# Transformer layer with parallel grouped-query attention and top-two routed expert feed-forward

A Trainium2 kernel in raw Bass, and a series of changes to it. Each change is traced through the code, then its result is given.

The kernel normalises `x` half a sequence at a time, projects and rotates queries and keys, stores them as high and low parts in `q_hl` and `k_st`, and routes each token to two experts. Expert slots then run as a pipeline over TensorE, ScalarE and VectorE, with rows loaded from `rows_in` and results stored to `rows_out` through two alternating buffers. Attention runs over `G = B * KV` groups of two query halves: TensorE scores into `mx_ps` for the row maxima and into `st_ps` for the exponentials, and `values` accumulates into `o_ps`, which VectorE normalises and GpSimd copies into `attn_t`. A last loop projects each tile with `wo_s`, adds it to `xs`, into which GpSimd has mixed the expert outputs, and stores it. Every engine has its own instruction stream, and counting semaphores order all traffic between them.

## The inputs

The reference program's inputs, by name, type and shape:

~~~text
L0_attn_x: float32 [2, 1024, 256]
L0_attn_W_q: float32 [256, 256]
L0_attn_W_k: float32 [256, 64]
L0_attn_W_v: float32 [256, 64]
L0_attn_W_o: float32 [256, 256]
L0_ffn_Wr: float32 [256, 8]
L0_ffn_Wg: float32 [8, 256, 256]
L0_ffn_Wu: float32 [8, 256, 256]
L0_ffn_Wd: float32 [8, 256, 256]
~~~

## The kernel

This version passes the check below. Parts that the changes do not touch are left out, as marked.

~~~python
import math
from contextlib import ExitStack
import numpy as np
import concourse.bass as bass
from concourse import mybir
F32 = mybir.dt.float32
F32R = mybir.dt.float32r
I32 = mybir.dt.int32
U32 = mybir.dt.uint32
ALU = mybir.AluOpType
ACT = mybir.ActivationFunctionType
X_AXIS = mybir.AxisListType.X
P = 128
HD = 16
LN_EPS = 1e-5
CLAMP = 7.0
FAR = 3.0e38
def build(nc, x, w_q, w_k, w_v, w_o, w_r, w_g, w_u, w_d, cos_t, sin_t, out):
    B, S, D = x.shape
    C = D // P
    NH = w_q.shape[1] // HD
    KV = w_k.shape[1] // HD
    R = NH // KV
    E, _, F = w_g.shape
    NT = B * S // P
    ST_T = S // P
    G = B * KV
    HALF = S // 2
    KT = S // P
    QT = HALF // P
    TB = 4
    STACK = 4 * HD
    AUG = STACK + 2
    SLOTS = 2 * NT + E
    NA = R * QT * 2
# ... lines 36 to 39 left out
    q_hl = nc.dram_tensor("q_hl", [B, NH, 2 * HD, S], F32, kind="Internal").ap()
    k_st = nc.dram_tensor("k_st", [B, KV, STACK, S], F32, kind="Internal").ap()
    rows_in = nc.dram_tensor("rows_in", [SLOTS * P, D], F32, kind="Internal").ap()
    rows_out = nc.dram_tensor("rows_out", [SLOTS * P, D], F32, kind="Internal").ap()
    with ExitStack() as ctx:
        def sb(name, shape, dt=F32):
            return ctx.enter_context(nc.sbuf_tensor(name, shape, dt))
        def sem(name):
            return ctx.enter_context(nc.semaphore(name))
# ... lines 49 to 99 left out
        def in_spare(n, width):
            return spare[:, n * width:(n + 1) * width]
# ... lines 102 to 111 left out
        qb = [sb(f"qb{h}", [AUG, R, HALF], F32R) for h in range(2)]
        ka = [sb(f"ka{p}", [STACK, S], F32R) for p in range(2)]
        kb = [sb(f"kb{p}", [AUG, S], F32R) for p in range(2)]
        v_st = [sb(f"v_st{p}", [P, KT, 32]) for p in range(2)]
        mx = sb("mx", [P, R * QT, 2])
        neg_mx = sb("neg_mx", [P, R * QT])
        m_hi = [sb(f"m_hi{h}", [R * QT, P], F32R) for h in range(2)]
        m_lo = [sb(f"m_lo{h}", [R * QT, P], F32R) for h in range(2)]
        rden = sb("rden", [P, HALF // 32])
        y_got = [rope_a[0][:, k * D:(k + 1) * D] for k in range(2)]
        fin = [rope_a[1][:, k * D:(k + 1) * D] for k in range(2)]
        attn_c = [rope_b[i][:, :].rearrange("p (k n) -> p k n", k=KV) for i in range(2)]
        bank = [ctx.enter_context(nc.psum_tensor(f"bank{i}", [P, 1024], F32)) for i in range(4)]
        def half_bank(i):
            return bank[i // 2][:, 512 * (i % 2):512 * (i % 2) + 512]
# ... lines 127 to 136 left out
        mx_ps = [half_bank(4), half_bank(5)]
        o_ps = half_bank(6)
        mt_ps = half_bank(7)
        wo_ps = [half_bank(0), half_bank(1)]
# ... lines 141 to 144 left out
        rows_zeroed = sem("rows_zeroed")
        pool_made = sem("pool_made")
        vec_made = sem("vec_made")
        dve_ln = sem("dve_ln")
# ... lines 149 to 190 left out
        mx_scored = sem("mx_scored")
        mx_taken = sem("mx_taken")
        neg_mx_ready = sem("neg_mx_ready")
        mt_ready = sem("mt_ready")
        m_hi_ready = sem("m_hi_ready")
        m_ready = sem("m_ready")
        st_ready = sem("st_ready")
        exp_done = sem("exp_done")
        products_done = sem("products_done")
        o_free = sem("o_free")
        norm = sem("norm")
        attn_ready = sem("attn_ready")
        o_t_free = sem("o_t_free")
        y_gathered = sem("y_gathered")
        mix = sem("mix")
        mixed = sem("mixed")
        attn_copied = sem("attn_copied")
        wo_ready = sem("wo_ready")
        fin_ready = sem("fin_ready")
        stored = [sem(f"stored{i}") for i in range(2)]
        block = ctx.enter_context(nc.Block())
        @block.sync
        def _(sp):
            def load_x(b, h):
                t0 = b * ST_T + h * TB
                sp.dma_start(xs[:, t0:t0 + TB, :], xt[:, t0:t0 + TB, :]).then_inc(x_loaded[h], 16)
            load_x(0, 0)
            load_x(0, 1)
            for b in range(1, B):
                for h in range(2):
                    sp.wait_ge(x_loaded[h], 16 * b)
                    load_x(b, h)
            with sp.Fori(0, E) as e:
                for c in range(C):
                    sp.dma_start(wgu[:, e, c, 0:F], w_g[e, c * P:(c + 1) * P, :]).then_inc(experts_loaded, 16)
                    sp.dma_start(wgu[:, e, c, F:2 * F], w_u[e, c * P:(c + 1) * P, :]).then_inc(experts_loaded, 16)
                    sp.dma_start(wdn[:, e, c, :], w_d[e, c * P:(c + 1) * P, :]).then_inc(experts_loaded, 16)
            for b in range(B):
                for h in range(2):
                    n = 6 * b + 3 * h
                    cols = slice(h * HALF, (h + 1) * HALF)
                    for m in range(2):
                        sp.wait_ge(lo_ready, n + m + 1)
                        q_rows = q_hl[b, 8 * m:8 * m + 8, :, cols].rearrange("n (s d) q -> s n d q", s=2)
                        sp.dma_start(q_rows[0], rope_hi[m][:, :].bitcast(F32)).then_inc(qk_stored[m], 16)
                        sp.dma_start(q_rows[1], rope_lo[m][:, :].bitcast(F32)).then_inc(qk_stored[m], 16)
                    sp.wait_ge(lo_ready, n + 3)
# ... lines 238 to 240 left out
            def load_rows(t, i):
                sp.dma_start(rows[i][:, :], rows_in[bass.ts(t, P), :]).then_inc(rows_loaded[i], 16)
            def store_rows(t, i):
                sp.wait_ge(y_copied, t + 1)
                sp.dma_start(rows_out[bass.ts(t, P), :], y_s[i][:, :]).then_inc(y_stored[i], 16)
            sp.wait_ge(scattered, 16 * 2 * NT)
            load_rows(0, 0)
            load_rows(1, 1)
            with sp.Fori(0, SLOTS // 2 - 1) as j:
                for i in range(2):
                    sp.wait_ge(xt_ready, 2 * j + i + 1)
                    load_rows(2 * j + i + 2, i)
                    store_rows(2 * j + i, i)
            for i in range(2):
                store_rows(SLOTS - 2 + i, i)
            def load_q(dst, done, g, h):
                b, kv = g // KV, g % KV
                src = q_hl[b].rearrange("(r k) d q -> k d r q", k=KV)[kv][:, :, h * HALF:(h + 1) * HALF]
                for j in range(2):
                    sp.dma_start(dst[h][2 * HD * j:2 * HD * (j + 1), :, :].bitcast(F32), src).then_inc(done[h], 16)
            def load_k(dst, done, g, p):
                sp.dma_start(dst[p][0:STACK, :].bitcast(F32), k_st[g // KV, g % KV]).then_inc(done[p], 16)
            def load_m(h):
                for row, part in ((STACK, m_hi), (STACK + 1, m_lo)):
                    sp.dma_start(qb[h][row:row + 1, :, :].rearrange("o r (t c) -> o (r t) c", c=P).bitcast(F32),
                                 part[h][:, :].bitcast(F32)).then_inc(qb_loaded[h], 16)
# ... lines 267 to 271 left out
            load_k(ka, ka_loaded, 1, 1)
            load_k(kb, kb_loaded, 0, 0)
            for h in range(2):
                load_q(qb, qb_loaded, 0, h)
                sp.wait_ge(mx_scored, NA * (h + 1))
                load_q(qa, qa_loaded, 1, h)
                sp.wait_ge(m_ready, h + 1)
                load_m(h)
            def period(g, p, last):
                if not last:
                    sp.wait_ge(mx_scored, 2 * NA * (g + 1))
                    load_k(ka, ka_loaded, g + 2, p)
                sp.wait_ge(st_ready, 2 * KT * 2 * g + 1)
                load_k(kb, kb_loaded, g + 1, 1 - p)
                for h in range(2):
                    u = 2 * g + h
                    if not last:
                        sp.wait_ge(mx_scored, NA * (u + 3))
                        load_q(qa, qa_loaded, g + 2, h)
                    sp.wait_ge(st_ready, 2 * KT * (u + 1))
                    load_q(qb, qb_loaded, g + 1, h)
                    sp.wait_ge(m_ready, u + 3)
                    load_m(h)
            with sp.Fori(0, G // 2 - 1) as j:
                for p in range(2):
                    period(2 * j + p, p, False)
            period(G - 2, 0, True)
            def store(t, i):
                sp.wait_ge(fin_ready, t + 1)
                sp.dma_start(out_t[:, t, :], fin[i][:, :]).then_inc(stored[i], 16)
            with sp.Fori(0, NT // 2) as j:
                for i in range(2):
                    store(2 * j + i, i)
            for i in range(2):
                sp.wait_ge(stored[i], 16 * NT // 2)
        @block.gpsimd
        def _(pool):
            pool.memset(zeros[:, :], 0.0).then_inc(pool_made, 1)
            pool.memset(ident[:, :], 0.0).then_inc(pool_made, 1)
            pool.memset(earlier[:, :], 1.0).then_inc(pool_made, 1)
            pool.memset(ones[:, :], 1.0).then_inc(pool_made, 1)
            pool.wait_ge(pool_made, 4)
            pool.affine_select(out=ident[:, :], in_=ident[:, :], compare_op=ALU.not_equal, fill=1.0,
                               base=0, pattern=[[-1, P]], channel_multiplier=1).then_inc(pool_made, 1)
            pool.affine_select(out=earlier[:, :], in_=earlier[:, :], compare_op=ALU.is_gt, fill=0.0,
                               base=0, pattern=[[1, P]], channel_multiplier=-1).then_inc(pool_made, 1)
            pool.memset(eps[:, :], LN_EPS).then_inc(pool_made, 1)
            pool.iota(expert_no[:, :, :], pattern=[[0, 2 * NT], [1, E]], base=0, channel_multiplier=0,
                      allow_small_or_imprecise_dtypes=True).then_inc(pool_made, 1)
            pool.iota(limit[:, :, :], pattern=[[0, E], [P, NT]], base=0, channel_multiplier=0,
                      allow_small_or_imprecise_dtypes=True).then_inc(pool_made, 1)
            pool.iota(slot_no[:, :, :], pattern=[[1, SLOTS], [0, E]], base=0, channel_multiplier=0,
                      allow_small_or_imprecise_dtypes=True).then_inc(pool_made, 1)
            for p in range(2):
                pool.memset(v_st[p][:, :, HD + 1:], 0.0).then_inc(pool_made, 1)
                pool.memset(v_st[p][:, :, HD:HD + 1], 1.0).then_inc(pool_made, 1)
            pool.sem_inc(o_t_free, 2)
            pool.memset(wo_s[:, :, :], 0.0).then_inc(pool_made, 1)
            for b in range(B):
                for h in range(2):
                    k = 2 * b + h
                    pool.wait_ge(xn_ready, k + 1)
                    pool.tensor_copy(xn[:, bass.ds(b * ST_T + h * TB, TB), :], xn_st[h][:, :, :]).then_inc(xn_kept, 1)
                    for m in range(3):
                        rows_m = (P, P, KV * HD)[m]
                        pool.wait_ge(swapped, 3 * k + m + 1)
                        pool.tensor_tensor(rope_b[m][0:rows_m, :], rope_b[m][0:rows_m, :],
                                           sin_s[0:rows_m, h * HALF:(h + 1) * HALF], ALU.mult).then_inc(sin_done, 1)
            pool.wait_ge(places_ready, 1)
            pool.wait_ge(xn_kept, 2 * B)
# ... lines 342 to 346 left out
            def stage_v(g, p):
                pool.tensor_copy(v_st[p][:, :, 0:HD],
                                 v_all[:, (g // KV) * ST_T:(g // KV + 1) * ST_T, (g % KV) * HD:(g % KV + 1) * HD]).then_inc(v_staged, 1)
# ... lines 350 to 353 left out
            for i in range(2):
                pool.wait_ge(y_stored[i], 16 * SLOTS // 2)
            def mix_tile(t):
                for k in range(2):
# ... lines 358 to 368 left out
                pool.tensor_tensor(xs[:, t, :], xs[:, t, :], y_got[0][:, :], ALU.add).then_inc(mix, 1)
                pool.wait_ge(mix, 4 * t + 4)
            for g in range(G):
                for t in range(g * NT // G, (g + 1) * NT // G):
                    mix_tile(t)
                for h in range(2):
                    u = 2 * g + h
                    pool.wait_ge(attn_ready, u + 1)
                    q0 = (g // KV) * S + h * HALF
                    pool.tensor_copy(attn_t[:, g % KV, q0:q0 + HALF], o_t[h]).then_inc(o_t_free, 1)
                if g < G - 2:
                    pool.wait_ge(products_done, 2 * KT * (g + 1))
                    stage_v(g + 2, g % 2)
            pool.engine_nop().then_inc(mixed, 1) if False else None
        @block.scalar
        def _(act):
            for c in range(C):
                rows_c = slice(c * P, (c + 1) * P)
                act.dma_start(wqk[:, c, 0:NH * HD], w_q[rows_c, :]).then_inc(small_loaded, 16)
                act.dma_start(wqk[:, c, NH * HD:], w_k[rows_c, :]).then_inc(small_loaded, 16)
                act.dma_start(wvr[:, c, 0:KV * HD], w_v[rows_c, :]).then_inc(small_loaded, 16)
                act.dma_start(wvr[:, c, KV * HD:], w_r[rows_c, :]).then_inc(small_loaded, 16)
            act.dma_start(cos_s[:, :], cos_t).then_inc(small_loaded, 16)
            act.dma_start(sin_s[:, :], sin_t).then_inc(small_loaded, 16)
            act.wait_ge(pool_made, 15)
            for r in range(R):
                act.dma_start(wo_s[32 * r:32 * r + HD, :, :],
                              w_o.rearrange("(r k d) n -> r d k n", r=R, d=HD)[r]).then_inc(wo_loaded, 16)
            act.dma_start(rows_in.rearrange("(t p) d -> p t d", p=P),
                          zeros[:, :].unsqueeze(1).to_broadcast([P, SLOTS, D])).then_inc(rows_zeroed, 16)
            for b in range(B):
                for h in range(2):
                    k = 2 * b + h
                    act.wait_ge(stats_ready, k + 1)
                    act.activation(std[h][:, :], mean_var[h][:, :, 1], ACT.Sqrt, bias=eps[:, 0:1]).then_inc(std_ready, 1)
                    for c in range(C):
                        act.wait_ge(tr_ready, C * k + c + 1)
                        act.activation(xn_t[h][:, c, :], tr_ps[c], ACT.Copy).then_inc(xn_t_ready, 1)
                    for m in range(3):
                        rows_m = (P, P, KV * HD)[m]
# ... lines 409 to 417 left out
            act.activation(gate_t[:, 1, :], gate_t[:, 0, :], ACT.Exp).then_inc(gate_exp, 1)
            def expert(t, i, first, last):
                if not first:
                    act.wait_ge(ht_ready, t)
                    act.activation(act_t[1 - i][:, :, :].rearrange("p c n -> p (c n)"), ht_ps[1 - i][:, 0:F],
                                   ACT.Copy).then_inc(act_t_ready, 1)
                if not last:
                    act.wait_ge(xt_ready, t + 2)
                    act.activation(rows_t[1 - i][:, :, :].rearrange("p c n -> p (c n)"), xt_ps[1 - i][:, 0:D],
                                   ACT.Copy).then_inc(rows_t_ready, 1)
                act.wait_ge(gu_ready, t + 1)
                act.activation(act_g[i][:, :], gu_ps[i][:, 0:F], ACT.Silu).then_inc(silu_ready, 1)
            act.wait_ge(xt_ready, 1)
            act.activation(rows_t[0][:, :, :].rearrange("p c n -> p (c n)"), xt_ps[0][:, 0:D],
                           ACT.Copy).then_inc(rows_t_ready, 1)
            expert(0, 0, True, False)
            expert(1, 1, False, False)
            with act.Fori(1, SLOTS // 2 - 1) as j:
                for i in range(2):
                    expert(2 * j + i, i, False, False)
            expert(SLOTS - 2, 0, False, False)
            expert(SLOTS - 1, 1, False, True)
            act.wait_ge(ht_ready, SLOTS)
            act.activation(act_t[1][:, :, :].rearrange("p c n -> p (c n)"), ht_ps[1][:, 0:F],
                           ACT.Copy).then_inc(act_t_ready, 1)
            def exps(u, first=False):
                for kt in range(KT):
                    s = KT * u + kt
                    if not first or kt >= 2:
                        act.wait_ge(products_done, s - 1)
                    for j in range(2):
                        act.wait_ge(st_ready, 2 * s + j + 1)
                        act.activation(probs[kt % 2][:, 2 * j:2 * j + 2, :].rearrange("p r q -> p (r q)"),
                                       st_ps[j][:, :], ACT.Exp, scale=1.0 / math.sqrt(HD)).then_inc(exp_done, 1)
            exps(0, True)
            with act.Fori(1, 2 * G) as u:
                exps(u)
            act.wait_ge(o_t_free, 2 * G + 2)
            def copy_attn(j, first=False):
                for i in range(2):
                    t = 2 * j + i
                    if not first:
                        act.wait_ge(wo_ready, t - 1)
                    act.activation(attn_c[i][:, :, :], attn_t[:, :, bass.ts(t, P)], ACT.Copy).then_inc(attn_copied, 1)
            copy_attn(0, True)
            with act.Fori(1, NT // 2) as j:
                copy_attn(j)
        @block.vector
        def _(dve):
            dve.sem_inc(o_free, 1)
            for p in range(2):
                nc.vector.memset(kb[p][STACK:AUG, :].bitcast(F32), 1.0).then_inc(vec_made, 1)
            for b in range(B):
                for h in range(2):
                    k = 2 * b + h
                    t0 = b * ST_T + h * TB
                    N_LN = 3
                    dve.wait_ge(x_loaded[h], 16 * (b + 1))
                    for j in range(TB):
                        last = nc.vector.bn_stats(stats[h][:, j, :], xs[:, t0 + j, :])
                    last.then_inc(dve_ln, 1)
                    dve.wait_ge(dve_ln, N_LN * k + 1)
                    for j in range(TB):
                        last = nc.vector.bn_aggr(mean_var[h][:, j, :], stats[h][:, j, :])
                    last.then_inc(stats_ready, 1)
                    dve.wait_ge(std_ready, k + 1)
                    nc.vector.reciprocal(rstd[h][:, :], std[h][:, :]).then_inc(dve_ln, 1)
                    dve.wait_ge(dve_ln, N_LN * k + 2)
                    dve.wait_ge(stats_ready, k + 1)
                    dve.wait_ge(xn_kept, k - h)
                    dve.wait_ge(tr_ready, C * (k - h))
                    for j in range(TB):
                        last = nc.vector.tensor_scalar(xn_st[h][:, j, :], xs[:, t0 + j, :], mean_var[h][:, j, 0:1],
                                                       rstd[h][:, j:j + 1], ALU.subtract, ALU.mult)
                    last.then_inc(xn_ready, 1)
                    nc.vector.engine_nop().then_inc(dve_ln, 1)
                    dve.wait_ge(vr_ready, k + 1)
                    vr = vr_ps[:, 0:TB * (KV * HD + E)].rearrange("p (t n) -> p t n", t=TB)
# ... lines 496 to 503 left out
                    for m in range(3):
                        rows_m = (P, P, KV * HD)[m]
                        dve.wait_ge(swapped, 3 * k + m + 1)
                        nc.vector.tensor_tensor(rope_a[m][0:rows_m, :], rope_a[m][0:rows_m, :],
                                                cos_s[0:rows_m, h * HALF:(h + 1) * HALF], ALU.mult).then_inc(cos_done, 1)
                    for m in range(3):
                        rows_m = (P, P, KV * HD)[m]
# ... lines 511 to 521 left out
            def link(ins):
                ins.then_inc(route, 1)
                n_route[0] += 1
                dve.wait_ge(route, n_route[0])
            dve.wait_ge(vr_taken, 4 * B)
            numbers = expert_no[:, 0:NT, :]
            def pick(lg, k):
                link(nc.vector.tensor_reduce(top[:, k, :], lg[:, :, :], X_AXIS, ALU.max))
                link(nc.vector.tensor_tensor(cand[:, :, :], lg[:, :, :],
                                             top[:, k, :].unsqueeze(2).to_broadcast([P, NT, E]), ALU.is_ge))
                link(nc.vector.scalar_tensor_tensor(cand[:, :, :], cand[:, :, :], -float(E), numbers,
                                                    ALU.mult, ALU.add))
                link(nc.vector.tensor_reduce(choice[:, k, :], cand[:, :, :], X_AXIS, ALU.min))
                link(nc.vector.tensor_scalar(choice[:, k, :], choice[:, k, :], float(E), None, ALU.add))
                link(nc.vector.tensor_tensor(onehot[:, k, :, :], numbers,
                                             choice[:, k, :].unsqueeze(2).to_broadcast([P, NT, E]), ALU.is_equal))
# ... lines 538 to 540 left out
            pick(logits2, 1)
            nc.vector.engine_nop().then_inc(choices_ready, 1)
            nc.vector.tensor_tensor(gate_t[:, 0, :], top[:, 1, :], top[:, 0, :], ALU.subtract).then_inc(diff_ready, 1)
            flat = "p t e -> p (t e)"
# ... lines 545 to 564 left out
            ends = cum[csrc]
            link(nc.vector.tensor_tensor(slot_ge[:, :, :], ends[:, :].unsqueeze(1).to_broadcast([P, SLOTS, E]),
                                         slot_no[:, :, :], ALU.is_le))
            link(nc.vector.reduce_sum(slot_e[:, :], slot_ge[:, :, :], axis=X_AXIS))
# ... lines 569 to 583 left out
            nc.vector.tensor_tensor(gate[:, 1, :], gate_t[:, 1, :], gate[:, 0, :], ALU.mult).then_inc(gates_ready, 1)
            def expert(t, i):
                dve.wait_ge(silu_ready, t + 1)
                nc.vector.tensor_scalar(act_g[i][:, :], act_g[i][:, :], CLAMP, -CLAMP, ALU.min, ALU.max).then_inc(clip_done, 1)
                dve.wait_ge(clip_done, t + 1)
                nc.vector.tensor_tensor(act_h[i][:, :], gu_ps[i][:, F:2 * F], act_g[i][:, :], ALU.mult).then_inc(act_ready, 1)
            def take_y(t, i, reused):
                dve.wait_ge(y_ready, t + 1)
                if reused is not None:
                    dve.wait_ge(y_stored[i], reused)
                nc.vector.tensor_copy(y_s[i][:, :], y_ps[i][:, 0:D]).then_inc(y_copied, 1)
            expert(0, 0)
            expert(1, 1)
            take_y(0, 0, None)
            expert(2, 0)
            take_y(1, 1, None)
            expert(3, 1)
            take_y(2, 0, 16)
            with dve.Fori(2, SLOTS // 2) as j:
                expert(2 * j, 0)
                take_y(2 * j - 1, 1, 16 * (j - 1))
                expert(2 * j + 1, 1)
                take_y(2 * j, 0, 16 * j)
            take_y(SLOTS - 1, 1, 16 * (SLOTS // 2 - 1))
            def maxima(v, h, n0):
                for a in range(NA):
                    dve.wait_ge(mx_scored, n0 + a + 1)
                    nc.vector.reduce_max(mx[:, a // 2, a % 2:a % 2 + 1], mx_ps[a % 2], axis=X_AXIS).then_inc(mx_taken, 1)
                dve.wait_ge(mx_taken, n0 + NA)
                nc.vector.tensor_reduce(neg_mx[:, :], mx[:, :, :], X_AXIS, ALU.max, negate=True).then_inc(neg_mx_ready, 1)
            def split_maxima(v, h, loaded):
                dve.wait_ge(mt_ready, v + 1)
                if loaded is not None:
                    dve.wait_ge(qb_loaded[h], loaded)
                nc.vector.tensor_copy(m_hi[h][:, :], mt_ps[0:R * QT, 0:P]).then_inc(m_hi_ready, 1)
                dve.wait_ge(m_hi_ready, v + 1)
                nc.vector.tensor_tensor(m_lo[h][:, :], mt_ps[0:R * QT, 0:P], m_hi[h][:, :].bitcast(F32),
                                        ALU.subtract).then_inc(m_ready, 1)
            def normalise(u, h):
                dve.wait_ge(products_done, KT * (u + 1))
                nc.vector.transpose(o_q[:, :], o_ps).then_inc(o_free, 1)
                dve.wait_ge(o_free, u + 2)
                o_b = o_q[:, :].rearrange("p (n d) -> p n d", d=32)
                n_b = o_n[:, :].rearrange("p (n d) -> p n d", d=32)
                nc.vector.reciprocal(rden[:, :], o_b[:, :, HD]).then_inc(norm, 1)
                dve.wait_ge(norm, 2 * u + 1)
                nc.vector.tensor_tensor(n_b[:, :, :], o_b[:, :, :],
                                        rden[:, :].unsqueeze(2).to_broadcast([P, HALF // 32, 32]), ALU.mult).then_inc(norm, 1)
                dve.wait_ge(norm, 2 * u + 2)
                dve.wait_ge(o_t_free, u + 1)
                nc.vector.transpose(o_t[h], o_n[:, :]).then_inc(attn_ready, 1)
            for h in range(2):
                maxima(h, h, NA * h)
                split_maxima(h, h, None)
            with dve.Fori(0, G - 1) as g:
                for h in range(2):
                    u = 2 * g + h
                    maxima(u + 2, h, NA * (u + 2))
                    split_maxima(u + 2, h, 64 * (g + 1))
                    normalise(u, h)
            for h in range(2):
                normalise(2 * G - 2 + h, h)
            dve.wait_ge(mix, 4 * NT)
            def finish(j, first=False):
                for i in range(2):
                    t = 2 * j + i
                    dve.wait_ge(wo_ready, t + 1)
                    if not first:
                        dve.wait_ge(stored[i], 16 * j)
                    nc.vector.tensor_tensor(fin[i][:, :], wo_ps[i][:, 0:D], xs[:, t, :], ALU.add).then_inc(fin_ready, 1)
            finish(0, True)
            with dve.Fori(1, NT // 2) as j:
                finish(j)
        @block.tensor
        def _(pe):
            mm = nc.tensor.matmul
            pe.wait_ge(pool_made, 15)
            pe.wait_ge(small_loaded, 16 * (4 * C + 2))
            for b in range(B):
                for h in range(2):
                    k = 2 * b + h
                    pe.wait_ge(xn_ready, k + 1)
# ... lines 666 to 673 left out
                    NV = KV * HD + E
# ... lines 675 to 687 left out
            hot = onehot[:, :, :, :].rearrange("p k t e -> p (k t e)")
            mm(rank_ps[:, 0:2 * NT * E], earlier[:, :], hot, start=True, stop=True)
            mm(total_ps[:, 0:2 * NT * E], ones[:, :], hot, start=True, stop=True).then_inc(counts_ready, 1)
            def to_columns(t, i):
                for c in range(C):
                    last = nc.tensor.transpose(xt_ps[i][:, c * P:(c + 1) * P], rows[i][:, c * P:(c + 1) * P], ident[:, :])
                last.then_inc(xt_ready, 1)
            def gate_up(t, i):
                e = pe.value_load(slot_ei[0:1, bass.ds(t, 1)], min_val=0, max_val=E - 1)
                pe.wait_ge(rows_t_ready, t + 1)
                for c in range(C):
                    last = mm(gu_ps[i][:, :], rows_t[i][:, c, :], wgu[:, e, c, :], start=(c == 0), stop=(c == C - 1))
                last.then_inc(gu_ready, 1)
            def act_columns(t, i):
                pe.wait_ge(act_ready, t + 1)
                for c in range(C):
                    last = nc.tensor.transpose(ht_ps[i][:, c * P:(c + 1) * P], act_h[i][:, c * P:(c + 1) * P], ident[:, :])
                last.then_inc(ht_ready, 1)
            def down(t, i, reused):
                e = pe.value_load(slot_ei[0:1, bass.ds(t, 1)], min_val=0, max_val=E - 1)
                if reused:
                    pe.wait_ge(y_copied, t - 1)
                pe.wait_ge(act_t_ready, t + 1)
                for c in range(C):
                    last = mm(y_ps[i][:, 0:D], act_t[i][:, c, :], wdn[:, e, c, :], start=(c == 0), stop=(c == C - 1))
                last.then_inc(y_ready, 1)
            def expert(t, i, first, last, old=True):
                gate_up(t, i)
                if not first:
                    act_columns(t - 1, 1 - i)
                if not last:
                    pe.wait_ge(rows_loaded[1 - i], 16 * ((t + 1) // 2 + 1) if isinstance(t, int) else old)
                    to_columns(t + 1, 1 - i)
                if not first:
                    down(t - 1, 1 - i, not isinstance(t, int) or t >= 3)
            pe.wait_ge(places_ready, 1)
            pe.wait_ge(experts_loaded, 16 * 3 * C * E)
            pe.wait_ge(rows_loaded[0], 16)
            to_columns(0, 0)
            expert(0, 0, True, False)
            expert(1, 1, False, False)
            expert(2, 0, False, False)
            expert(3, 1, False, False)
            with pe.Fori(2, SLOTS // 2 - 1) as j:
                expert(2 * j, 0, False, False, 16 * (j + 1))
                expert(2 * j + 1, 1, False, False, 16 * (j + 2))
            expert(SLOTS - 2, 0, False, False)
            expert(SLOTS - 1, 1, False, True)
            act_columns(SLOTS - 1, 1)
            down(SLOTS - 1, 1, True)
            def score_max(h, p, a, n0):
                r, qt, kh = a // (2 * QT), a // 2 % QT, a % 2
                pe.wait_ge(mx_taken, n0 + a - 1)
                mm(mx_ps[a % 2], qa[h][:, r, qt * P:(qt + 1) * P], ka[p][:, kh * HALF:(kh + 1) * HALF],
                   start=True, stop=True).then_inc(mx_scored, 1)
            def turn_maxima(v):
                pe.wait_ge(neg_mx_ready, v + 1)
                nc.tensor.transpose(mt_ps[0:R * QT, 0:P], neg_mx[:, :], ident[:, :]).then_inc(mt_ready, 1)
            def scores(h, p, kt, s):
                for j in range(2):
                    if s is not None:
                        pe.wait_ge(exp_done, 2 * (s - 1) + j + 1)
                    for r in (2 * j, 2 * j + 1):
                        last = mm(st_ps[j][:, (r - 2 * j) * HALF:(r - 2 * j + 1) * HALF],
                                  kb[p][:, kt * P:(kt + 1) * P], qb[h][:, r, :], start=True, stop=True)
                    last.then_inc(st_ready, 1)
            def values(p, kt, s, u):
                pe.wait_ge(exp_done, 2 * (s + 1))
                if kt == 0:
                    pe.wait_ge(o_free, u + 1)
                for r in range(R):
                    last = mm(o_ps[32 * r:32 * (r + 1), :], v_st[p][:, kt, :], probs[kt % 2][:, r, :],
                              start=(kt == 0), stop=(kt == KT - 1))
                last.then_inc(products_done, 1)
            pe.wait_ge(y_copied, SLOTS)
            pe.wait_ge(ka_loaded[0], 16)
            for h in range(2):
                pe.wait_ge(qa_loaded[h], 32)
                for a in range(NA):
                    r, qt, kh = a // (2 * QT), a // 2 % QT, a % 2
                    if NA * h + a >= 2:
                        pe.wait_ge(mx_taken, NA * h + a - 1)
                    mm(mx_ps[a % 2], qa[h][:, r, qt * P:(qt + 1) * P], ka[0][:, kh * HALF:(kh + 1) * HALF],
                       start=True, stop=True).then_inc(mx_scored, 1)
                turn_maxima(h)
            pe.wait_ge(vec_made, 2)
# ... lines 774 to 776 left out
            def group(g, p, last):
                for h in range(2):
                    u = 2 * g + h
                    n0 = NA * (u + 2)
                    for kt in range(KT):
                        s = KT * u + kt
                        if kt < KT - 1:
                            scores(h, p, kt + 1, s + 1)
                        elif h == 0:
                            pe.wait_ge(qb_loaded[1], 64 * (g + 1))
                            scores(1, p, 0, s + 1)
                        elif not last:
                            pe.wait_ge(kb_loaded[1 - p], 16 * ((g - p) // 2 + p) + 16)
                            pe.wait_ge(qb_loaded[0], 64 * (g + 2))
                            scores(0, 1 - p, 0, s + 1)
                        if h == 0 and kt == 0:
                            pe.wait_ge(v_staged, g + 1)
                        values(p, kt, s, u)
                        if not last:
                            if kt == 0:
                                pe.wait_ge(qa_loaded[h], 32 * (g + 2))
                                if h == 0:
                                    pe.wait_ge(ka_loaded[1 - p], 16 * ((g - p) // 2 + p) + 16)
                            for a in range(NA // KT * kt, NA // KT * (kt + 1)):
                                score_max(h, 1 - p, a, n0)
                    if not last:
                        turn_maxima(u + 2)
            with pe.Fori(0, G // 2 - 1) as j:
                for p in range(2):
                    group(2 * j + p, p, False)
            group(G - 2, 0, False)
            group(G - 1, 1, True)
            pe.wait_ge(wo_loaded, 16 * R)
            def project(j, first=False):
                for i in range(2):
                    t = 2 * j + i
                    pe.wait_ge(attn_copied, t + 1)
                    if not first:
                        pe.wait_ge(fin_ready, t - 1)
                    for kv in range(KV):
                        last = mm(wo_ps[i][:, 0:D], attn_c[i][:, kv, :], wo_s[:, kv, :], start=(kv == 0), stop=(kv == KV - 1))
                    last.then_inc(wo_ready, 1)
            project(0, True)
            with pe.Fori(1, NT // 2) as j:
                project(j)
def rope_tables(seq):
    half = HD // 2
    freqs = (np.float32(1.0) / np.power(np.float32(10000.0), np.arange(half, dtype=np.float32) / np.float32(half))).astype(np.float32)
    angles = np.arange(seq, dtype=np.float32)[:, None] * freqs[None, :]
    dims = np.arange(P) % HD
    sign = np.where(dims % 2 == 0, -1.0, 1.0).astype(np.float32)
    cos_t = np.cos(angles)[:, dims // 2].T
    sin_t = np.sin(angles)[:, dims // 2].T * sign[:, None]
    return np.ascontiguousarray(cos_t, np.float32), np.ascontiguousarray(sin_t, np.float32)
NAMES = ["L0_attn_x", "L0_attn_W_q", "L0_attn_W_k", "L0_attn_W_v", "L0_attn_W_o",
         "L0_ffn_Wr", "L0_ffn_Wg", "L0_ffn_Wu", "L0_ffn_Wd"]
def kernel(**inputs):
    import concourse.bacc as bacc
    from concourse.bass_utils import run_bass_kernel_spmd
    nc = bacc.Bacc("TRN2", target_bir_lowering=False, num_devices=1)
    arrays = {f"in_{n}": np.ascontiguousarray(inputs[n]) for n in NAMES}
    seq = arrays["in_L0_attn_x"].shape[1]
    arrays["rope_cos"], arrays["rope_sin"] = rope_tables(seq)
    args = [nc.dram_tensor(n, a.shape, F32, kind="ExternalInput").ap() for n, a in arrays.items()]
    out = nc.dram_tensor("out", arrays["in_L0_attn_x"].shape, F32, kind="ExternalOutput").ap()
    build(nc, *args, out)
    r = run_bass_kernel_spmd(nc, [arrays], core_ids=[0])
    return r.results[0]["out"]
~~~

## The check

Each version is built for the chip and then run in the instruction-level simulator with its race detector on. The run must end, and the outputs must be finite and agree with the reference within bounds. A version can fail by a data race (a PSUM bank conflict among them), a semaphore race, a deadlock, NaN or inf, wrong values, a read of memory that it has not written, or a refusal by the build. The simulator fills memory that was never written with NaN and refuses most reads of bytes that still belong to an earlier tile.

## Change 1, to the kernel above

~~~diff
--- before.py
+++ after.py
@@ -197,10 +197,10 @@
         st_ready = sem("st_ready")
         exp_done = sem("exp_done")
         products_done = sem("products_done")
-        o_free = sem("o_free")
+        o_taken = sem("o_taken")
         norm = sem("norm")
         attn_ready = sem("attn_ready")
-        o_t_free = sem("o_t_free")
+        attn_kept = sem("attn_kept")
         y_gathered = sem("y_gathered")
         mix = sem("mix")
         mixed = sem("mixed")
@@ -281,7 +281,7 @@
                 if not last:
                     sp.wait_ge(mx_scored, 2 * NA * (g + 1))
                     load_k(ka, ka_loaded, g + 2, p)
-                sp.wait_ge(st_ready, 2 * KT * 2 * g + 1)
+                sp.wait_ge(st_ready, 2 * KT * 2 * g)
                 load_k(kb, kb_loaded, g + 1, 1 - p)
                 for h in range(2):
                     u = 2 * g + h
@@ -325,7 +325,6 @@
             for p in range(2):
                 pool.memset(v_st[p][:, :, HD + 1:], 0.0).then_inc(pool_made, 1)
                 pool.memset(v_st[p][:, :, HD:HD + 1], 1.0).then_inc(pool_made, 1)
-            pool.sem_inc(o_t_free, 2)
             pool.memset(wo_s[:, :, :], 0.0).then_inc(pool_made, 1)
             for b in range(B):
                 for h in range(2):
@@ -375,7 +374,7 @@
                     u = 2 * g + h
                     pool.wait_ge(attn_ready, u + 1)
                     q0 = (g // KV) * S + h * HALF
-                    pool.tensor_copy(attn_t[:, g % KV, q0:q0 + HALF], o_t[h]).then_inc(o_t_free, 1)
+                    pool.tensor_copy(attn_t[:, g % KV, q0:q0 + HALF], o_t[h]).then_inc(attn_kept, 1)
                 if g < G - 2:
                     pool.wait_ge(products_done, 2 * KT * (g + 1))
                     stage_v(g + 2, g % 2)
@@ -452,19 +451,14 @@
             exps(0, True)
             with act.Fori(1, 2 * G) as u:
                 exps(u)
-            act.wait_ge(o_t_free, 2 * G + 2)
-            def copy_attn(j, first=False):
+            act.wait_ge(attn_kept, 2 * G)
+            with act.Fori(0, NT // 2) as j:
                 for i in range(2):
                     t = 2 * j + i
-                    if not first:
-                        act.wait_ge(wo_ready, t - 1)
+                    act.wait_ge(wo_ready, 2 * j)
                     act.activation(attn_c[i][:, :, :], attn_t[:, :, bass.ts(t, P)], ACT.Copy).then_inc(attn_copied, 1)
-            copy_attn(0, True)
-            with act.Fori(1, NT // 2) as j:
-                copy_attn(j)
         @block.vector
         def _(dve):
-            dve.sem_inc(o_free, 1)
             for p in range(2):
                 nc.vector.memset(kb[p][STACK:AUG, :].bitcast(F32), 1.0).then_inc(vec_made, 1)
             for b in range(B):
@@ -621,8 +615,8 @@
                                         ALU.subtract).then_inc(m_ready, 1)
             def normalise(u, h):
                 dve.wait_ge(products_done, KT * (u + 1))
-                nc.vector.transpose(o_q[:, :], o_ps).then_inc(o_free, 1)
-                dve.wait_ge(o_free, u + 2)
+                nc.vector.transpose(o_q[:, :], o_ps).then_inc(o_taken, 1)
+                dve.wait_ge(o_taken, u + 1)
                 o_b = o_q[:, :].rearrange("p (n d) -> p n d", d=32)
                 n_b = o_n[:, :].rearrange("p (n d) -> p n d", d=32)
                 nc.vector.reciprocal(rden[:, :], o_b[:, :, HD]).then_inc(norm, 1)
@@ -630,7 +624,7 @@
                 nc.vector.tensor_tensor(n_b[:, :, :], o_b[:, :, :],
                                         rden[:, :].unsqueeze(2).to_broadcast([P, HALF // 32, 32]), ALU.mult).then_inc(norm, 1)
                 dve.wait_ge(norm, 2 * u + 2)
-                dve.wait_ge(o_t_free, u + 1)
+                dve.wait_ge(attn_kept, u - h)
                 nc.vector.transpose(o_t[h], o_n[:, :]).then_inc(attn_ready, 1)
             for h in range(2):
                 maxima(h, h, NA * h)
@@ -644,16 +638,12 @@
             for h in range(2):
                 normalise(2 * G - 2 + h, h)
             dve.wait_ge(mix, 4 * NT)
-            def finish(j, first=False):
+            with dve.Fori(0, NT // 2) as j:
                 for i in range(2):
                     t = 2 * j + i
                     dve.wait_ge(wo_ready, t + 1)
-                    if not first:
-                        dve.wait_ge(stored[i], 16 * j)
+                    dve.wait_ge(stored[i], 16 * j)
                     nc.vector.tensor_tensor(fin[i][:, :], wo_ps[i][:, 0:D], xs[:, t, :], ALU.add).then_inc(fin_ready, 1)
-            finish(0, True)
-            with dve.Fori(1, NT // 2) as j:
-                finish(j)
         @block.tensor
         def _(pe):
             mm = nc.tensor.matmul
@@ -726,9 +716,7 @@
             to_columns(0, 0)
             expert(0, 0, True, False)
             expert(1, 1, False, False)
-            expert(2, 0, False, False)
-            expert(3, 1, False, False)
-            with pe.Fori(2, SLOTS // 2 - 1) as j:
+            with pe.Fori(1, SLOTS // 2 - 1) as j:
                 expert(2 * j, 0, False, False, 16 * (j + 1))
                 expert(2 * j + 1, 1, False, False, 16 * (j + 2))
             expert(SLOTS - 2, 0, False, False)
@@ -754,7 +742,7 @@
             def values(p, kt, s, u):
                 pe.wait_ge(exp_done, 2 * (s + 1))
                 if kt == 0:
-                    pe.wait_ge(o_free, u + 1)
+                    pe.wait_ge(o_taken, u)
                 for r in range(R):
                     last = mm(o_ps[32 * r:32 * (r + 1), :], v_st[p][:, kt, :], probs[kt % 2][:, r, :],
                               start=(kt == 0), stop=(kt == KT - 1))
@@ -807,18 +795,14 @@
             group(G - 2, 0, False)
             group(G - 1, 1, True)
             pe.wait_ge(wo_loaded, 16 * R)
-            def project(j, first=False):
+            with pe.Fori(0, NT // 2) as j:
                 for i in range(2):
                     t = 2 * j + i
                     pe.wait_ge(attn_copied, t + 1)
-                    if not first:
-                        pe.wait_ge(fin_ready, t - 1)
+                    pe.wait_ge(fin_ready, 2 * j)
                     for kv in range(KV):
                         last = mm(wo_ps[i][:, 0:D], attn_c[i][:, kv, :], wo_s[:, kv, :], start=(kv == 0), stop=(kv == KV - 1))
                     last.then_inc(wo_ready, 1)
-            project(0, True)
-            with pe.Fori(1, NT // 2) as j:
-                project(j)
 def rope_tables(seq):
     half = HD // 2
     freqs = (np.float32(1.0) / np.power(np.float32(10000.0), np.arange(half, dtype=np.float32) / np.float32(half))).astype(np.float32)
~~~

The change renames `o_free` and `o_t_free` to `o_taken` and `attn_kept` without their initial increments, shifts several wait counts, and folds peeled iterations into loops. Two things are to be checked: whether all reads of `kb[1 - p]` by the previous group are finished at `st_ready` of `2 * KT * 2 * g`, and whether the new `o_taken` and `attn_kept` counts protect `o_ps` and `o_t[h]` from early overwriting.

Each `scores` call raises `st_ready` twice, and a group makes `2 * KT` calls. `ST_T` is two halves of `TB` = 4 tiles, so `KT` = 8 and a group adds 32. Group g-1 is the last to read `kb[1 - p]` before the reload, and its last call on that buffer has s = 16g - 1, which brings `st_ready` to 32g, exactly `2 * KT * 2 * g`. The Trainium skill's TensorE page has matmuls complete in program order, so that count covers all its reads. At g = 0 nothing has read `kb[1]`.

`normalise(u, h)` brings `o_taken` to u+1 once `o_ps` is read, and `values` waits for u before its first matmul of half u. GpSimd's copy of half u brings `attn_kept` to u+1. Overwriting `o_t[h]` needs the copy of half u-2, a count of u-1; `u - h` is u or u-1. The additional copy, of half u-1, waits for `attn_ready` u, raised earlier in VectorE's stream, so no circle forms.

In the folded tail, `2 * j` covers tile t-2 for both `i`. At j = 1 the expert loop waits for 32 and 48, the second and third loads.

Verdict: it passes the check.

Result: the version passed the check.

## Change 2, on top of change 1

This one passes the check and is taken as given; a later change starts from it.

~~~diff
--- before.py
+++ after.py
@@ -395,7 +395,7 @@
                               w_o.rearrange("(r k d) n -> r d k n", r=R, d=HD)[r]).then_inc(wo_loaded, 16)
             act.dma_start(rows_in.rearrange("(t p) d -> p t d", p=P),
                           zeros[:, :].unsqueeze(1).to_broadcast([P, SLOTS, D])).then_inc(rows_zeroed, 16)
-            for b in range(B):
+            with act.Fori(0, B) as b:
                 for h in range(2):
                     k = 2 * b + h
                     act.wait_ge(stats_ready, k + 1)
~~~

## Change 3, on top of change 2

~~~diff
--- before.py
+++ after.py
@@ -225,7 +225,7 @@
                     sp.dma_start(wgu[:, e, c, 0:F], w_g[e, c * P:(c + 1) * P, :]).then_inc(experts_loaded, 16)
                     sp.dma_start(wgu[:, e, c, F:2 * F], w_u[e, c * P:(c + 1) * P, :]).then_inc(experts_loaded, 16)
                     sp.dma_start(wdn[:, e, c, :], w_d[e, c * P:(c + 1) * P, :]).then_inc(experts_loaded, 16)
-            for b in range(B):
+            with sp.Fori(0, B) as b:
                 for h in range(2):
                     n = 6 * b + 3 * h
                     cols = slice(h * HALF, (h + 1) * HALF)
@@ -395,7 +395,7 @@
                               w_o.rearrange("(r k d) n -> r d k n", r=R, d=HD)[r]).then_inc(wo_loaded, 16)
             act.dma_start(rows_in.rearrange("(t p) d -> p t d", p=P),
                           zeros[:, :].unsqueeze(1).to_broadcast([P, SLOTS, D])).then_inc(rows_zeroed, 16)
-            with act.Fori(0, B) as b:
+            for b in range(B):
                 for h in range(2):
                     k = 2 * b + h
                     act.wait_ge(stats_ready, k + 1)
~~~

The change makes the sync queue's loop that stores rotated rows a `Fori` loop over `b`, and returns the ScalarE loop to Python unrolling. Two things are to be checked: whether `q_hl[b, 8 * m:8 * m + 8, :, cols]` with a runtime `b` addresses the intended rows after `rearrange`, and whether the `lo_ready` waits built from `n` precede each store of `rope_hi[m]` and `rope_lo[m]`.

`q_hl` has the shape `[B, NH, 2 * HD, S]`. Indexing it with `b` removes the leading dimension and leaves an offset of b · NH · 32 · S elements; the slices of 8 heads, 32 rows and `cols` are static. `rearrange` splits only the 32 rows into s = 2 and d = 16, a dimension that `b` does not enter. `q_rows[0]` and `q_rows[1]` are therefore the first and last 16 rows of heads 8m to 8m+7, and 8 · 16 gives the 128 rows of `rope_hi[m]` or `rope_lo[m]`. `load_q` indexes `q_hl[b]` with a loop-derived `b` in the same manner.

`n = 6 * b + 3 * h` is linear in the counter. The thresholds run 1, 2, 3, 4, 5, 6 in pass 0 and start at 7 in pass 1, each value once. `sp.wait_ge(lo_ready, n + m + 1)` stands before both DMAs of its `m`, and the Trainium skill's DMA page places a semaphore wait on the issuing sequencer before dispatch. Neither store can leave ahead of its count.

On ScalarE the Python loop emits the halves k = 0 to 2B-1 in order, with `stats_ready` thresholds 1 to 2B.

Verdict: it passes the check.

Result: the version passed the check.

## Change 4, on top of change 1

~~~diff
--- before.py
+++ after.py
@@ -325,8 +325,9 @@
             for p in range(2):
                 pool.memset(v_st[p][:, :, HD + 1:], 0.0).then_inc(pool_made, 1)
                 pool.memset(v_st[p][:, :, HD:HD + 1], 1.0).then_inc(pool_made, 1)
+                pool.memset(kb[p][STACK:AUG, :].bitcast(F32), 1.0).then_inc(pool_made, 1)
             pool.memset(wo_s[:, :, :], 0.0).then_inc(pool_made, 1)
-            for b in range(B):
+            with pool.Fori(0, B) as b:
                 for h in range(2):
                     k = 2 * b + h
                     pool.wait_ge(xn_ready, k + 1)
~~~

The change adds GpSimd memsets of `kb[p][STACK:AUG, :]` counted on `pool_made`, and makes GpSimd's loop over `b` a `Fori` loop. Two things are to be checked: whether a wait for `pool_made` at 15 still covers the memset of `wo_s` before ScalarE's DMAs write it, and whether the GpSimd and VectorE memsets of the same `kb` rows are ordered against each other.

GpSimd raises `pool_made` ten times up to the last `iota`, three times for each `p`, and once for `wo_s`: 17 in all. `act.wait_ge(pool_made, 15)` can pass with two outstanding, the final `wo_s` memset among them, so the DMAs into `wo_s` are not ordered behind it.

VectorE's memsets of `kb[p][STACK:AUG, :]` count on `vec_made`, for which GpSimd has no wait before its own, and VectorE waits for nothing before them. These two writers are unordered as well.

A conflict inside GpSimd comes sooner. For p = 0 the memset of `v_st[p][:, :, HD:HD + 1]` is increment 12 and that of `kb[p]` is 13; the only wait before them is `pool.wait_ge(pool_made, 4)`. The first spans 128 partitions, so Q7 core 4 writes 64–79. The second starts at `STACK` = 64, and its two rows, dealt to the cores by their count from that start partition, do not fall to core 4. The Trainium skill's GPSIMD page says consecutive Pool instructions are no barrier between cores. Two cores may write the same 16 partitions at once, which can corrupt data on the chip. This exists as soon as memset 13 issues, before its write can meet VectorE's and before the count can reach 15.

Verdict: it fails with a data race.

Result: the version failed with a data race.

~~~text
RaceCondition: Serialization hazard (Pool instruction with Q7 core 4 writing SBUF partitions 64-79 then Pool instruction with Q7 core 0 writing SBUF partitions 64-79): the earlier instruction is Pool instruction #17 and engine Pool is only synchronized with Pool instructions through #8 when the current instruction issues; two Q7 cores both reading, or both writing, the same 16 SBUF partitions at the same time can corrupt data and hang the Pool engine (seen on trn2 hardware). Make the Pool engine wait for the earlier instruction's completion before it issues the current one.
Earlier instruction:
I-473 :  PL Memset out=[dt.float32@v_st0_set+16:[[256, 128], [32, 8]]] mode=Const constant=1065353216  update:S[pool_made]++1
Current instruction:
[cut]
~~~
